# A change to a kernel

A Trainium2 kernel in raw Bass. Each change is traced through the code before it is run; then its result is given, and at the end why.

## The inputs

From the reference program:

~~~python
kernel_name = 'mk_dlrm_tower_d1_rec_r8_f7c4b3'
~~~

The reference program's inputs, by name, type and shape:

~~~text
r_dense_t: float32 [2048, 256]
ids: int32 [2048, 26]
tbl_0: float32 [12500, 64]
tbl_1: float32 [1250, 64]
tbl_2: float32 [125000, 64]
tbl_3: float32 [12500, 64]
tbl_4: float32 [1000, 64]
tbl_5: float32 [12500, 64]
tbl_6: float32 [1000, 64]
tbl_7: float32 [12500, 64]
tbl_8: float32 [125000, 64]
tbl_9: float32 [1000, 64]
tbl_10: float32 [1000, 64]
tbl_11: float32 [1000, 64]
tbl_12: float32 [1000, 64]
tbl_13: float32 [125000, 64]
tbl_14: float32 [12500, 64]
tbl_15: float32 [1250, 64]
tbl_16: float32 [1000, 64]
tbl_17: float32 [1250, 64]
tbl_18: float32 [1250, 64]
tbl_19: float32 [12500, 64]
tbl_20: float32 [12500, 64]
tbl_21: float32 [1000, 64]
tbl_22: float32 [12500, 64]
tbl_23: float32 [1000, 64]
tbl_24: float32 [1250, 64]
tbl_25: float32 [1250, 64]
W_top1: float32 [768, 512]
b_top1: float32 [512]
W_top2: float32 [512, 256]
b_top2: float32 [256]
W_top3: float32 [256, 1]
L0_rec_Wd: float32 [128, 256]
L0_rec_gd: float32 [128]
L0_rec_bd: float32 [128]
L0_rec_Ws: float32 [128, 64]
L0_rec_gs: float32 [128]
L0_rec_bs: float32 [128]
L0_rec_Wsi: float32 [32, 26]
L0_rec_gsi: float32 [32]
L0_rec_bsi: float32 [32]
L0_rec_Wl: float32 [512, 528]
L0_rec_gl: float32 [512]
L0_rec_bl: float32 [512]
~~~

## The kernel

This version passes the check below.

~~~python
from contextlib import ExitStack
import numpy as np
import concourse.bass as bass
from concourse import mybir
F32 = mybir.dt.float32
I32 = mybir.dt.int32
ALU = mybir.AluOpType
ACT = mybir.ActivationFunctionType
AX = mybir.AxisListType
P = 128
B = 2048
NS = 26
D = 64
E = 128
PR = 32
MAXD = 512
KEEP = 384
DD = 256
H1, H2 = 512, 256
EPS = 1e-5
UNIT = 128
NU = B // UNIT
BLK = 64
TILES = BLK * NS // P
COLS = 2 * D
SUP = 256
NSUP = B // SUP
GRP = 16
ZC = PR + 2
C0 = 2
CZ = C0 + ZC
SLOTS = 6
SPAN = ((0, 11, 2, 2), (11, 23, 4, 2), (23, 32, 6, 0))
BASE = (0, 22, 70)
QS = 8
KT1 = (KEEP + DD) // P
EB = 3
DB = 4
GROUPS = ((0, 4), (4, 7), (7, 10), (10, 13))
PIECES = ((0, 2), (2, 4), (4, 6))
HALVES = ((0, 2), (2, 4)), ((4, 6), (6, 7)), ((7, 9), (9, 10)), ((10, 12), (12, 13))
WIDE = 2
TILE = PR * WIDE
ROUNDS = ((0, 4), (4, 8))
NR = len(ROUNDS)
def first_sample(t):
    return P * t // NS
def mix_pieces(h):
    out = []
    for t in range(GRP * NS * h // P, (GRP * NS * (h + 1) - 1) // P + 1):
        lo = max(GRP * h, first_sample(t))
        hi = min(GRP * (h + 1) - 1, (P * t + P - 1) // NS)
        out.append((t, lo, hi - lo + 1))
    return out
TURN_AT, GRAM_AT, SCALE_AT, MIX_AT, PROJ_AT, CHAIN_AT, PROD_AT, ZOUT_AT = 1, 1, 1, 2, 2, 2, 4, 4
XCOL_AT, SUMCOL_AT, MOVE_AT, FLAT_AT, TURNZ_AT, GAINZ_AT = 3, 4, 7, 9, 12, 13
TOP1_AT, TOP2_AT, TOP3_AT = (18, 19, 20), 24, 25
LAST = NSUP - 1
TAIL = 8 * LAST + 7
LAST1_AT, LAST2_AT, LAST3_AT = (TAIL + 7, TAIL + 8), (TAIL + 8, TAIL + 9), (TAIL + 9, TAIL + 10)
RELU1_AT, RELU2_AT = (TAIL + 8, TAIL + 9), (TAIL + 9, TAIL + 10)
STEPS = TAIL + 12
def chunk(s, lag):
    c = s - lag
    return (c // 4, c % 4) if 0 <= c < 4 * NU else None
def unit(s, lag):
    c = s - lag
    return c // 4 if c >= 0 and c % 4 == 0 and c // 4 < NU else None
def sup(s, lag):
    c = s - lag
    return c // 8 if c >= 0 and c % 8 == 0 and c // 8 < NSUP else None
def x_of(s, part):
    if s == part:
        return 0
    i = sup(s, part - 3)
    return i if i else None
def top1_of(s, part):
    if s == TAIL + (4, 4, 5)[part]:
        return LAST - 1
    j = sup(s, TOP1_AT[part])
    return j if j is not None and j < LAST - 1 else None
def top2_of(s):
    if s == TAIL + 6:
        return LAST - 1
    j = sup(s, TOP2_AT)
    return j if j is not None and j < LAST - 1 else None
def top3_of(s):
    if s == TAIL + 7:
        return LAST - 1
    j = sup(s, TOP3_AT)
    return j if j is not None and j < LAST - 1 else None
def col_of(s, lag):
    if s == lag:
        return 0
    u = unit(s, lag - 1)
    return u if u else None
def flat_of(s):
    if s > TAIL:
        return {TAIL + 2: (NU - 2, (0,)), TAIL + 3: (NU - 2, (1, 2)), TAIL + 6: (NU - 1, (0, 1, 2))}.get(s)
    for piece in range(3):
        u = unit(s, FLAT_AT + piece)
        if u is not None:
            return u, (piece,)
    return None
def turn_z_of(s):
    if s > TAIL + 1:
        return {TAIL + 4: NU - 2, TAIL + 7: NU - 1}.get(s)
    return unit(s, TURNZ_AT)
def gains_z_of(s):
    if s > TAIL + 2:
        return {TAIL + 6: NU - 2, TAIL + 8: NU - 1}.get(s)
    return unit(s, GAINZ_AT)
def half_of(s, steps):
    return steps.index(s) if s in steps else None
def dlrm(nc, x_in, out):
    with ExitStack() as ctx:
        def sb(name, shape, dt=F32):
            return ctx.enter_context(nc.sbuf_tensor(name, shape, dt))
        def ps(name):
            return ctx.enter_context(nc.psum_tensor(name, [P, 512], F32))
        def sem(name):
            return ctx.enter_context(nc.semaphore(name))
        ids = sb("ids", [P, NU * 2 * TILES], I32)
        row0 = sb("row0", [P, 2 * TILES], I32)
        eye = sb("eye", [P, P])
        ones = sb("ones", [P, P])
        epsc = sb("epsc", [P, 1])
        wt2 = sb("wt2", [P, E])
        gsb = sb("gsb", [P, E])
        wc2 = sb("wc2", [P, P])
        gram_w = sb("gram_w", [P, P])
        proj = sb("proj", [P, E])
        mixrows = sb("mixrows", [P, TILES, PR])
        mixmask = sb("mixmask", [P, TILES, 6])
        mix_w = sb("mix_w", [P, TILES, 6, PR])
        cvec = sb("cvec", [P, PR])
        biasc = sb("biasc", [P, PR])
        small = sb("small", [P, 24])
        vecs = sb("vecs", [P, 21])
        gscol, gdcol, bdcol, gpcol, bpcol = (vecs[:, c:c + 1] for c in range(5))
        bscol, growcol = vecs[:, 5:6], vecs[:, 20:21]
        glc, blc = vecs[:, 6:9], vecs[:, 9:12]
        b1c, b2c, w3c = vecs[:, 12:16], vecs[:, 16:18], vecs[:, 18:20]
        gq = sb("gq", [P, SLOTS])
        bq = sb("bq", [P, QS])
        wdt = sb("wdt", [P, 2, E])
        wz = sb("wz", [P, SLOTS, MAXD])
        w1 = sb("w1", [P, KT1, H1])
        w2 = sb("w2", [P, 4, H2])
        sel = sb("sel", [P, 4, P])
        emb = sb("emb", [P, EB, TILES, COLS])
        embt = sb("embt", [P, 2, 512])
        prod = sb("prod", [P, TILES, COLS])
        wsib = prod[:, :, :].rearrange("p t c -> p (t c)")[:, 0:PR * NS].rearrange("p (v n) -> p v n", n=NS)
        var = sb("var", [P, 2 * TILES])
        std = sb("std", [P, 2 * TILES])
        us = sb("us", [P, 2, 512])
        tt = sb("tt", [P, 2, UNIT // WIDE, ZC, WIDE])
        sq = sb("sq", [P, 2 * GRP, PR])
        ssum = sb("ssum", [P, 2, 2 * GRP])
        sstd = sb("sstd", [P, 2, 2 * GRP])
        zbig = sb("zbig", [P, 2, WIDE, CZ, 32])
        wfull = sb("wfull", [P, QS, MAXD])
        zs = sb("zs", [P, 4, SLOTS, 32])
        zr = sb("zr", [P, SLOTS, P])
        zt = sb("zt", [P, 3, SUP])
        h1 = sb("h1", [P, 4, SUP])
        h2 = sb("h2", [P, 2, SUP])
        wx = h1[:, 0:2, :].rearrange("p c b -> p (c b)")
        zn = sb("zn", [P, KEEP])
        part = sb("part", [P, MAXD])
        hst = sb("hst", [P, 6])
        hmv = sb("hmv", [P, 2])
        hstd = sb("hstd", [P, 1])
        hrs = sb("hrs", [P, 1])
        dense = sb("dense", [P, DB, 2, SUP])
        xb = sb("xb", [P, 2, E])
        xs = sb("xs", [P, SUP])
        xsum = sb("xsum", [P, 2, 4, 32])
        xst = sb("xst", [P, 2, 6])
        xmv = sb("xmv", [P, 2, 2])
        xstd = sb("xstd", [P, 2])
        xrs = sb("xrs", [P, 2])
        yrow = sb("yrow", [1, SUP])
        bank_t, bank_g, bank_u = ps("bank_t"), ps("bank_g"), ps("bank_u")
        bank_y = [ps("bank_y0"), ps("bank_y1")]
        bank_z = ps("bank_z")
        bank_h, bank_m = ps("bank_h"), ps("bank_m")
        last_banks = (bank_t, bank_u, bank_y[0], bank_y[1])
        ld_ids, ld_small, ld_late, ld_mlp = sem("ld_ids"), sem("ld_small"), sem("ld_late"), sem("ld_mlp")
        ids_ok = sem("ids_ok")
        emb_in = [[sem(f"emb_in{e}_{c}") for c in range(4)] for e in range(EB)]
        dense_in = [sem(f"dense_in{c}") for c in range(DB)]
        pre_v, pre_p, pre_a = sem("pre_v"), sem("pre_p"), sem("pre_a")
        late_v, late_p, part_ok, ones_ok = sem("late_v"), sem("late_p"), sem("part_ok"), sem("ones_ok")
        turned, embt_ok, grammed, prod_ok = sem("turned"), sem("embt_ok"), sem("grammed"), sem("prod_ok")
        var_ok, vclip_ok, std_ok, rstd_ok, scaled = (
            sem("var_ok"), sem("vclip_ok"), sem("std_ok"), sem("rstd_ok"), sem("scaled"))
        mixed, u_ok, projected = sem("mixed"), sem("u_ok"), sem("projected")
        y_ok, sq_ok, ssum_ok, sstd_ok, srs_ok, t_ok = (
            sem("y_ok"), sem("sq_ok"), sem("ssum_ok"), sem("sstd_ok"), sem("srs_ok"), sem("t_ok"))
        xcol_ok, z_done, zc_ok, sumcol_ok = sem("xcol_ok"), sem("z_done"), sem("zc_ok"), sem("sumcol_ok")
        zs_in, zr_ok = [sem("zs_in0"), sem("zs_in1")], sem("zr_ok")
        flat_done, hst_ok, hmv_ok, hstd_ok, hrs_ok, zn_ok = (
            sem("flat_done"), sem("hst_ok"), sem("hmv_ok"), sem("hstd_ok"), sem("hrs_ok"), sem("zn_ok"))
        znt_done, zt_ok = sem("znt_done"), sem("zt_ok")
        top1_done, h1_ok = sem("top1_done"), sem("h1_ok")
        last_done = sem("last_done")
        top2_done, h2_ok, top3_done, y_out = sem("top2_done"), sem("h2_ok"), sem("top3_done"), sem("y_out")
        x_done, xst_ok, xmv_ok, xstd_ok, xrs_ok, xn_ok, xt_done, xs_ok, sx_done, sx_ok = (
            sem("x_done"), sem("xst_ok"), sem("xmv_ok"), sem("xstd_ok"), sem("xrs_ok"), sem("xn_ok"),
            sem("xt_done"), sem("xs_ok"), sem("sx_done"), sem("sx_ok"))
        stored = sem("stored")
        N_SMALL = 9
        N_LATE = 6
        def after(eng, s, value):
            if value > 0:
                eng.wait_ge(s, value)
        def rows_from(b, j, part):
            v0, v1, rows, col = SPAN[part]
            low = TILE * (j // WIDE) + j % WIDE + WIDE * v0
            return zbig[low:low + WIDE * (v1 - v0 - 1) + 1:WIDE, b, j % WIDE, col:col + SLOTS * rows, :]
        def rows_to(j, part):
            v0, v1, rows, col = SPAN[part]
            return zs[BASE[part]:BASE[part] + (v1 - v0) * rows, j]
        block = ctx.enter_context(nc.Block())
        @block.gpsimd
        def _(pool):
            pool.wait_ge(ids_ok, 1)
            for u in range(NU):
                e = u % EB
                for c in range(4):
                    after(pool, mixed, 4 * (u - EB) + min(c + 2, 4))
                    after(pool, turned, 4 * u + c - 1)
                    for part, (t0, t1) in enumerate(HALVES[c]):
                        if part == 1:
                            after(pool, z_done, NR * (4 * u + c - 5) + 1)
                        for t in range(t0, t1):
                            for a in range(2):
                                col = 2 * TILES * u + 2 * t + a
                                pool.indirect_dma_start(
                                    emb[:, e, t, D * a:D * a + D], None, x_in["tables"],
                                    bass.IndirectOffsetOnAxis(ap=ids[:, col:col + 1], axis=0),
                                ).then_inc(emb_in[e][c], 16)
        @block.sync
        def _(sp):
            def load_dense(i):
                after(sp, top1_done, 2 * (i - DB) + 2)
                sp.dma_start(dense[:, i % DB, :, :], x_in["dense"][:, :, SUP * i:SUP * i + SUP]
                             ).then_inc(dense_in[i % DB], 16)
            sp.dma_start(ids[:, :], x_in["ids"]).then_inc(ld_ids, 16)
            sp.dma_start(row0[:, :], x_in["row0"]).then_inc(ld_ids, 16)
            sp.dma_start(wt2[0:D, :], x_in["wst"]).then_inc(ld_small, 16)
            sp.dma_start(wt2[D:P, :], x_in["wst"]).then_inc(ld_small, 16)
            sp.dma_start(eye[:, :], x_in["eye"]).then_inc(ld_small, 16)
            sp.dma_start(gsb[:, :], x_in["gs"].partition_broadcast(P)).then_inc(ld_small, 16)
            sp.dma_start(vecs[:, :], x_in["vecs"]).then_inc(ld_small, 16)
            sp.dma_start(wdt[:, :, :], x_in["wdt"]).then_inc(ld_small, 16)
            sp.dma_start(mixrows[:, :, :], x_in["mixrows"]).then_inc(ld_small, 16)
            sp.dma_start(mixmask[:, :, :], x_in["mixmask"]).then_inc(ld_small, 16)
            sp.dma_start(wsib, x_in["wsi"].partition_broadcast(P)).then_inc(ld_small, 16)
            load_dense(0)
            sp.dma_start(wfull[:, :, :], x_in["wfull"]).then_inc(ld_late, 16)
            sp.dma_start(bq[:, :], x_in["bq"]).then_inc(ld_late, 16)
            sp.dma_start(wz[:, :, :], x_in["wrows"]).then_inc(ld_late, 16)
            sp.dma_start(gq[:, :], x_in["gq"]).then_inc(ld_late, 16)
            sp.dma_start(wx, x_in["wx"]).then_inc(ld_late, 16)
            sp.dma_start(sel[:, :, :], x_in["sel"]).then_inc(ld_late, 16)
            for i in range(1, DB):
                load_dense(i)
            sp.dma_start(w1[:, :, :], x_in["w1"]).then_inc(ld_mlp, 16)
            sp.dma_start(w2[:, :, :], x_in["w2"]).then_inc(ld_mlp, 16)
            def move_products(u):
                sp.wait_ge(zc_ok, 4 * NR * (u + 1))
                sp.wait_ge(sumcol_ok, u + 1)
                after(sp, zr_ok, u)
                for j in range(4 if u < NU - 1 else 2):
                    for part in range(3):
                        sp.dma_start(rows_to(j, part), rows_from(u % 2, j, part)).then_inc(zs_in[u % 2], 16)
            for s in range(STEPS):
                u = unit(s, MOVE_AT)
                if u is not None:
                    move_products(u)
                i = sup(s, TOP2_AT)
                if i is not None and i + DB < NSUP:
                    load_dense(i + DB)
            sp.wait_ge(stored, 16 * NSUP)
        @block.tensor
        def _(pe):
            pe.wait_ge(pre_v, 3)
            pe.transpose(bank_t[:, 0:P], wt2[:, :], eye[:, :]).then_inc(pre_p, 1)
            pe.wait_ge(pre_a, 1)
            pe.matmul(bank_u[:, 0:D], wc2[:, :], wc2[:, 0:D], start=True, stop=True).then_inc(pre_p, 1)
            pe.wait_ge(pre_a, 3)
            def turn(u, k):
                e, (t0, t1) = u % EB, GROUPS[k]
                pe.wait_ge(emb_in[e][k], 16 * 2 * (t1 - t0) * (u // EB + 1))
                after(pe, embt_ok, 4 * u + k)
                after(pe, zc_ok, NR * (4 * u + k - 3))
                for t in range(t0, t1):
                    mm = pe.transpose(bank_t[:, P * (t - t0):P * (t - t0) + P], emb[:, e, t, :], eye[:, :])
                mm.then_inc(turned, 1)
            def gram(u, k):
                t0, t1 = GROUPS[k]
                pe.wait_ge(embt_ok, 4 * u + k + 1)
                after(pe, scaled, 4 * u + k)
                for t in range(t0, t1):
                    o = P * (t - t0)
                    mm = pe.matmul(bank_g[:, o:o + P], embt[:, k % 2, o:o + P], gram_w[:, :],
                                   start=True, stop=True)
                mm.then_inc(grammed, 1)
            def mix(u, h):
                e = u % EB
                pieces = mix_pieces(h)
                if u == 0 and h == 0:
                    pe.wait_ge(pre_v, 9)
                pe.wait_ge(scaled, 4 * u + h + 1)
                after(pe, u_ok, 4 * u + h)
                for c, (t, lo, cnt) in enumerate(pieces):
                    o = PR * (lo - GRP * h)
                    w0 = PR * (lo - first_sample(t))
                    mm = pe.matmul(
                        bank_u[:, o:o + PR * cnt], emb[:, e, t, :],
                        mix_w[:, t, :, :].rearrange("p s v -> p (s v)")[:, w0:w0 + PR * cnt],
                        start=(c == 0), stop=(c == len(pieces) - 1), skip_group_check=True)
                mm.then_inc(mixed, 1)
            def project(u, h):
                pe.wait_ge(u_ok, 4 * u + h + 1)
                after(pe, y_ok, 2 * (4 * u + h))
                for a in range(2):
                    q = slice(D * a, D * a + D)
                    mm = pe.matmul(bank_y[a][:, :], proj[q, :], us[q, h % 2, :], start=True, stop=True)
                mm.then_inc(projected, 1)
            def products(u, h, i):
                if i == 0:
                    pe.wait_ge(t_ok, 4 * u + h + 1)
                    pe.wait_ge(xcol_ok, u + 1)
                after(pe, zc_ok, NR * (4 * u + h))
                o_bank = (bank_z, bank_t)[i]
                g0, g1 = ROUNDS[i]
                for g in range(g0, g1):
                    for q in range(4 // WIDE):
                        o = ZC * WIDE * (g - g0)
                        some = tt[:, u % 2, 4 // WIDE * (8 * h + g) + q, :, :].rearrange("p c w -> p (c w)")
                        mm = pe.matmul(o_bank[TILE * q:TILE * q + TILE, o:o + ZC * WIDE],
                                       some[:, C0 * WIDE:ZC * WIDE], some, start=True, stop=True)
                mm.then_inc(z_done, 1)
            def flat(u, piece):
                s0, s1 = PIECES[piece]
                if piece == 0:
                    pe.wait_ge(zr_ok, u + 1)
                    after(pe, zt_ok, u)
                    if u == 0:
                        pe.wait_ge(late_v, 7)
                for s in range(s0, s1):
                    mm = pe.matmul(bank_h[:, :], zr[:, s, :], wz[:, s, :],
                                   start=(s == 0), stop=(s == SLOTS - 1))
                if s1 == SLOTS:
                    mm.then_inc(flat_done, 1)
            def turn_z(u):
                pe.wait_ge(zn_ok, u + 1)
                for c in range(3):
                    mm = pe.transpose(bank_h[:, P * c:P * c + P], zn[:, P * c:P * c + P], eye[:, :])
                mm.then_inc(znt_done, 1)
            def top1(j, piece):
                if piece == 0:
                    pe.wait_ge(zt_ok, 2 * j + 2)
                    pe.wait_ge(sx_ok, min(j + 3, NSUP))
                    after(pe, y_out, j)
                    if j == 0:
                        pe.wait_ge(ld_mlp, 32)
                if piece == 2:
                    pe.wait_ge(h1_ok, 2 * j + 1)
                for c in ((0,), (1,), (2, 3))[piece]:
                    for t in (3, 4, 0, 1, 2):
                        rhs = zt[:, t, :] if t < 3 else dense[:, j % DB, t - 3, :]
                        mm = pe.matmul(bank_m[:, SUP * (c % 2):SUP * (c % 2) + SUP],
                                       w1[:, t, P * c:P * c + P], rhs, start=(t == 3), stop=(t == 2))
                if piece > 0:
                    mm.then_inc(top1_done, 1)
            def open_last():
                pe.wait_ge(y_ok, 8 * NU)
                pe.wait_ge(zc_ok, 4 * NR * NU)
                for c in range(4):
                    for t in (3, 4):
                        pe.matmul(last_banks[c][:, 0:UNIT], w1[:, t, P * c:P * c + P],
                                  dense[:, LAST % DB, t - 3, UNIT:2 * UNIT], start=(t == 3), stop=False)
            def last1(a):
                cols = slice(UNIT * a, UNIT * a + UNIT)
                pe.wait_ge(zt_ok, NU - 1 + a)
                if a == 0:
                    pe.wait_ge(scaled, 4 * NU)
                for c in range(4):
                    if a == 0:
                        o, first = bank_g[:, UNIT * c:UNIT * c + UNIT], (3, 4)
                    else:
                        o, first = last_banks[c][:, 0:UNIT], ()
                    for t in first + (0, 1, 2):
                        rhs = zt[:, t, cols] if t < 3 else dense[:, LAST % DB, t - 3, cols]
                        mm = pe.matmul(o, w1[:, t, P * c:P * c + P], rhs, start=(t == 3), stop=(t == 2))
                    if a == 1:
                        mm.then_inc(last_done, 1)
                if a == 0:
                    mm.then_inc(top1_done, 1)
            def last2(a):
                cols = slice(UNIT * a, UNIT * a + UNIT)
                pe.wait_ge(h1_ok, 2 * LAST + 1 + a)
                o = bank_h if a else bank_m
                if a == 0:
                    pe.wait_ge(y_out, LAST)
                else:
                    pe.wait_ge(zt_ok, NU)
                for c in range(2):
                    for t in range(4):
                        mm = pe.matmul(o[:, UNIT * c:UNIT * c + UNIT], w2[:, t, P * c:P * c + P],
                                       h1[:, t, cols], start=(t == 0), stop=(t == 3))
                mm.then_inc(top2_done, 1)
            def last3(a):
                cols = slice(UNIT * a, UNIT * a + UNIT)
                pe.wait_ge(h2_ok, LAST + 1 + a)
                pe.wait_ge(t_ok, 4 * NU)
                pe.wait_ge(zc_ok, 4 * NR * NU)
                for c in range(2):
                    mm = pe.matmul(bank_z[0:1, cols], w3c[:, c:c + 1], h2[:, c, cols],
                                   start=(c == 0), stop=(c == 1))
                mm.then_inc(top3_done, 1)
            def top2(j):
                pe.wait_ge(h1_ok, 2 * j + 2)
                pe.wait_ge(sx_ok, min(j + 4, NSUP))
                after(pe, y_out, j)
                for c in range(2):
                    for t in range(4):
                        mm = pe.matmul(bank_m[:, SUP * c:SUP * c + SUP], w2[:, t, P * c:P * c + P],
                                       h1[:, t, :], start=(t == 0), stop=(t == 3))
                mm.then_inc(top2_done, 1)
            def top3(j):
                pe.wait_ge(h2_ok, j + 1)
                for c in range(2):
                    mm = pe.matmul(bank_m[0:1, 0:SUP], w3c[:, c:c + 1], h2[:, c, :],
                                   start=(c == 0), stop=(c == 1))
                mm.then_inc(top3_done, 1)
            def dense_x(i):
                pe.wait_ge(dense_in[i % DB], 16 * (i // DB + 1))
                after(pe, sx_ok, i)
                after(pe, h1_ok, 2 * (i - 2))
                for a in range(2):
                    for c in range(2):
                        mm = pe.matmul(bank_m[:, E * a:E * a + E], dense[:, i % DB, c, P * a:P * a + P],
                                       wdt[:, c, :], start=(c == 0), stop=(c == 1))
                mm.then_inc(x_done, 1)
            def turn_x(i):
                pe.wait_ge(xn_ok, 2 * i + 2)
                for a in range(2):
                    mm = pe.transpose(bank_m[:, P * a:P * a + P], xb[:, a, :], eye[:, :])
                mm.then_inc(xt_done, 1)
            def sum_x(i):
                pe.wait_ge(xs_ok, i + 1)
                pe.matmul(bank_m[:, SUP:2 * SUP], ones[:, :], xs[:, :], start=True, stop=True
                          ).then_inc(sx_done, 1)
            def late(s):
                if s == 4:
                    pe.wait_ge(late_v, 2)
                    pe.matmul(bank_h[:, :], sel[:, 0, :], part[:, :], start=True, stop=True).then_inc(late_p, 1)
                if s == 5:
                    pe.wait_ge(late_v, 4)
                    pe.matmul(bank_h[:, :], sel[:, 1, :], part[:, :], start=True, stop=True).then_inc(late_p, 1)
                if s == 6:
                    pe.wait_ge(late_v, 5)
                    pe.matmul(bank_h[:, :], sel[:, 2, :], part[:, :], start=True, stop=True).then_inc(late_p, 1)
                if s == 7:
                    pe.wait_ge(late_v, 6)
                    pe.matmul(bank_h[:, :], sel[:, 3, :], wx, start=True, stop=True).then_inc(late_p, 1)
            for s in range(STEPS):
                c = chunk(s, TURN_AT)
                if c:
                    turn(*c)
                c = chunk(s, MIX_AT)
                if c:
                    mix(*c)
                c = chunk(s, GRAM_AT)
                if c:
                    gram(*c)
                c = chunk(s, PROJ_AT)
                if c:
                    project(*c)
                pd = chunk(s, PROD_AT)
                if pd:
                    products(*pd, 0)
                    products(*pd, 1)
                for piece in range(3):
                    j = top1_of(s, piece)
                    if j is not None:
                        top1(j, piece)
                uf = flat_of(s)
                if uf:
                    for piece in uf[1]:
                        flat(uf[0], piece)
                j = top2_of(s)
                if j is not None:
                    top2(j)
                if s == TAIL + 6:
                    open_last()
                i = x_of(s, 0)
                if i is not None:
                    dense_x(i)
                i = x_of(s, 1)
                if i is not None:
                    turn_x(i)
                i = x_of(s, 2)
                if i is not None:
                    sum_x(i)
                u = turn_z_of(s)
                if u is not None:
                    turn_z(u)
                j = top3_of(s)
                if j is not None:
                    top3(j)
                a = half_of(s, LAST1_AT)
                if a is not None:
                    last1(a)
                a = half_of(s, LAST2_AT)
                if a is not None:
                    last2(a)
                a = half_of(s, LAST3_AT)
                if a is not None:
                    last3(a)
                late(s)
        @block.scalar
        def _(act):
            A = nc.scalar.activation
            act.wait_ge(pre_p, 1)
            act.copy(wc2[:, :], bank_t[:, 0:P]).then_inc(pre_a, 1)
            act.wait_ge(pre_p, 2)
            act.wait_ge(ones_ok, 1)
            act.mul(gram_w[0:D, 0:D], bank_u[0:D, 0:D], 1.0 / E).then_inc(pre_a, 1)
            act.mul(gram_w[D:P, D:P], bank_u[D:P, 0:D], 1.0 / E).then_inc(pre_a, 1)
            def rows_out(u, k):
                act.wait_ge(turned, 4 * u + k + 1)
                after(act, grammed, 4 * u + k - 1)
                w = P * (GROUPS[k][1] - GROUPS[k][0])
                act.copy(embt[:, k % 2, 0:w], bank_t[:, 0:w]).then_inc(embt_ok, 1)
            def root_e(u, k):
                act.wait_ge(vclip_ok, 4 * u + k + 1)
                c = slice(2 * GROUPS[k][0], 2 * GROUPS[k][1])
                A(std[:, c], var[:, c], ACT.Sqrt).then_inc(std_ok, 1)
            def mixed_out(u, h):
                act.wait_ge(mixed, 4 * u + h + 1)
                after(act, projected, 4 * u + h - 1)
                act.copy(us[:, h % 2, :], bank_u[:, :]).then_inc(u_ok, 1)
            def squares(u, h, a):
                act.wait_ge(y_ok, 2 * (4 * u + h) + a + 1)
                if a == 0:
                    after(act, ssum_ok, 4 * u + h)
                n = GRP // WIDE
                q0 = n * (2 * h + a)
                A(sq[:, GRP * a:GRP * a + GRP, :].rearrange("p (q w) v -> p q v w", w=WIDE),
                  tt[:, u % 2, q0:q0 + n, C0:ZC, :], ACT.Square).then_inc(sq_ok, 1)
            def root_s(u, h):
                act.wait_ge(ssum_ok, 4 * u + h + 1)
                A(sstd[:, h % 2, :], ssum[:, h % 2, :], ACT.Sqrt, bias=epsc[:, 0:1], scale=1.0 / PR
                  ).then_inc(sstd_ok, 1)
            def products_out(u, h, i):
                act.wait_ge(z_done, NR * (4 * u + h) + i + 1)
                if h == 0 and i == 0:
                    after(act, zs_in[u % 2], 12 * 16 * (u // 2))
                g0, g1 = ROUNDS[i]
                act.copy(zbig[:, u % 2, :, C0:CZ, 8 * h + g0:8 * h + g1],
                         (bank_z, bank_t)[i][:, 0:ZC * WIDE * (g1 - g0)].rearrange("p (g c w) -> p w c g", c=ZC, w=WIDE)
                         ).then_inc(zc_ok, 1)
            def z_rows(u):
                act.wait_ge(zs_in[u % 2], 12 * 16 * (u // 2 + 1))
                after(act, flat_done, u)
                act.copy(zr[:, :, :].rearrange("p s (j g) -> p s j g", j=4),
                         zs[:, :, :, :].rearrange("p j s g -> p s j g")).then_inc(zr_ok, 1)
            def xcol(u):
                act.wait_ge(xs_ok, u // 2 + 1)
                after(act, z_done, 4 * NR * (u - 1))
                act.copy(tt[:, u % 2, :, 0, :],
                         xs[:, UNIT * (u % 2):UNIT * (u % 2) + UNIT].rearrange("p (q w) -> p q w", w=WIDE)
                         ).then_inc(xcol_ok, 1)
            def place_sum_x(u):
                act.wait_ge(sx_ok, u // 2 + 1)
                after(act, zs_in[u % 2], 12 * 16 * (u // 2))
                for q in range(4 // WIDE):
                    rows = slice(TILE * q, TILE * q + TILE)
                    ins = act.copy(zbig[rows, u % 2, :, 0, :], xsum[rows, u % 2, WIDE * q:WIDE * q + WIDE, :])
                ins.then_inc(sumcol_ok, 1)
            def root_x(i):
                act.wait_ge(xmv_ok, i + 1)
                A(xstd[:, :], xmv[:, :, 1], ACT.Sqrt, bias=epsc[:, 0:1]).then_inc(xstd_ok, 1)
            def gains_x(i):
                act.wait_ge(xt_done, i + 1)
                after(act, sx_done, i)
                after(act, xcol_ok, 2 * i)
                A(xs[:, :].rearrange("p (a g j) -> p a j g", a=2, j=4),
                  bank_m[:, 0:SUP].rearrange("p (a j g) -> p a j g", a=2, j=4),
                  ACT.Identity, scale=gdcol, bias=bdcol).then_inc(xs_ok, 1)
            def sum_x_out(i):
                act.wait_ge(sx_done, i + 1)
                after(act, sumcol_ok, 2 * i)
                act.copy(xsum[:, :, :, :], bank_m[:, SUP:2 * SUP].rearrange("p (a g j) -> p a j g", a=2, j=4)
                         ).then_inc(sx_ok, 1)
            def root_h(u):
                act.wait_ge(hmv_ok, u + 1)
                A(hstd[:, :], hmv[:, 1:2], ACT.Sqrt, bias=epsc[:, 0:1]).then_inc(hstd_ok, 1)
            def gains_z(u):
                act.wait_ge(znt_done, u + 1)
                if u % 2 == 0:
                    after(act, top1_done, u)
                for c in range(3):
                    ins = A(zt[:, c, P * (u % 2):P * (u % 2) + P], bank_h[:, P * c:P * c + P], ACT.Identity,
                            scale=glc[:, c:c + 1], bias=blc[:, c:c + 1])
                ins.then_inc(zt_ok, 1)
            def relu1(j, pair):
                act.wait_ge(top1_done, 2 * j + pair + 1)
                if pair == 0:
                    after(act, top2_done, j)
                for c in (2 * pair, 2 * pair + 1):
                    ins = A(h1[:, c, :], bank_m[:, SUP * (c % 2):SUP * (c % 2) + SUP],
                            ACT.Relu, bias=b1c[:, c:c + 1])
                ins.then_inc(h1_ok, 1)
            def last_relu1(a):
                cols = slice(UNIT * a, UNIT * a + UNIT)
                if a == 0:
                    act.wait_ge(top1_done, 2 * LAST + 1)
                    act.wait_ge(top2_done, LAST)
                for c in range(4):
                    if a == 1:
                        act.wait_ge(last_done, c + 1)
                    o = last_banks[c][:, 0:UNIT] if a else bank_g[:, UNIT * c:UNIT * c + UNIT]
                    ins = A(h1[:, c, cols], o, ACT.Relu, bias=b1c[:, c:c + 1])
                ins.then_inc(h1_ok, 1)
            def last_relu2(a):
                cols = slice(UNIT * a, UNIT * a + UNIT)
                act.wait_ge(top2_done, LAST + 1 + a)
                act.wait_ge(top3_done, LAST)
                o = bank_h if a else bank_m
                for c in range(2):
                    ins = A(h2[:, c, cols], o[:, UNIT * c:UNIT * c + UNIT], ACT.Relu, bias=b2c[:, c:c + 1])
                ins.then_inc(h2_ok, 1)
            def last_store():
                act.wait_ge(top3_done, LAST + 2)
                act.wait_ge(stored, 16 * LAST)
                act.copy(yrow[:, :], bank_z[0:1, 0:SUP]).then_inc(y_out, 1)
                act.wait_ge(y_out, LAST + 1)
                act.dma_start(out[:, SUP * LAST:SUP * LAST + SUP], yrow[:, :]).then_inc(stored, 16)
            def move_rest():
                act.wait_ge(zc_ok, 4 * NR * NU)
                act.wait_ge(sumcol_ok, NU)
                act.wait_ge(zr_ok, NU - 1)
                for j in range(2, 4):
                    for part in range(3):
                        act.dma_start(rows_to(j, part), rows_from((NU - 1) % 2, j, part)
                                      ).then_inc(zs_in[(NU - 1) % 2], 16)
            def relu2(j):
                act.wait_ge(top2_done, j + 1)
                after(act, top3_done, j)
                for c in range(2):
                    ins = A(h2[:, c, :], bank_m[:, SUP * c:SUP * c + SUP], ACT.Relu,
                            bias=b2c[:, c:c + 1])
                ins.then_inc(h2_ok, 1)
            def store_y(j):
                act.wait_ge(top3_done, j + 1)
                after(act, stored, 16 * j)
                act.copy(yrow[:, :], bank_m[0:1, 0:SUP]).then_inc(y_out, 1)
                act.wait_ge(y_out, j + 1)
                act.dma_start(out[:, SUP * j:SUP * j + SUP], yrow[:, :]).then_inc(stored, 16)
            for s in range(STEPS):
                c = chunk(s, GRAM_AT)
                if c:
                    rows_out(*c)
                c = chunk(s, PROJ_AT)
                if c:
                    mixed_out(*c)
                c = chunk(s - 1, CHAIN_AT)
                if c:
                    root_s(*c)
                u = unit(s - 2, MOVE_AT)
                if u is not None:
                    z_rows(u)
                u = gains_z_of(s)
                if u is not None and u != NU - 2:
                    gains_z(u)
                j = top1_of(s, 2)
                if j is not None:
                    relu1(j, 0)
                j = top1_of(s - 1, 2)
                if j is not None:
                    relu1(j, 1)
                j = top2_of(s - 1)
                if j is not None:
                    relu2(j)
                j = top3_of(s - 1)
                if j is not None:
                    store_y(j)
                a = half_of(s, RELU1_AT)
                if a is not None:
                    last_relu1(a)
                a = half_of(s, RELU2_AT)
                if a is not None:
                    last_relu2(a)
                if s == TAIL + 11:
                    last_store()
                i = x_of(s - 1, 1)
                if i is not None:
                    gains_x(i)
                i = x_of(s - 1, 2)
                if i is not None:
                    sum_x_out(i)
                u = turn_z_of(s)
                if u is not None:
                    root_h(u)
                i = x_of(s, 1)
                if i is not None:
                    root_x(i)
                pj, se, pd = chunk(s, CHAIN_AT), chunk(s, SCALE_AT), chunk(s, ZOUT_AT)
                if se:
                    root_e(*se)
                if pd:
                    products_out(*pd, 0)
                    products_out(*pd, 1)
                if pj:
                    squares(*pj, 0)
                    squares(*pj, 1)
                if pd == (NU - 1, 3):
                    move_rest()
                u = col_of(s, XCOL_AT)
                if u is not None:
                    xcol(u)
                u = col_of(s, SUMCOL_AT)
                if u is not None:
                    place_sum_x(u)
                if gains_z_of(s) == NU - 2:
                    gains_z(NU - 2)
        @block.vector
        def _(dve):
            TT = dve.tensor_tensor
            dve.memset(epsc[:, :], EPS)
            dve.memset(ones[:, :], 1.0)
            dve.memset(gram_w[:, :], 0.0)
            dve.memset(zs[:, :, :, :], 0.0)
            dve.memset(zbig[:, :, :, 1, :], 1.0)
            dve.memset(tt[:, :, :, 1, :], 1.0).then_inc(ones_ok, 1)
            dve.wait_ge(ld_ids, 32)
            drawn = ids[:, :].rearrange("p (u c) -> p u c", c=2 * TILES)
            TT(drawn, drawn,
               row0[:, :].unsqueeze(1).broadcast_to([P, NU, 2 * TILES]), ALU.add).then_inc(ids_ok, 1)
            dve.wait_ge(ld_small, 16 * N_SMALL)
            dve.wait_ge(ones_ok, 1)
            dve.tensor_reduce(small[:, 0:1], wt2[:, :], AX.X, ALU.add).then_inc(pre_v, 1)
            dve.wait_ge(pre_v, 1)
            dve.tensor_scalar(small[:, 1:2], small[:, 0:1], 1.0 / E, None, ALU.mult).then_inc(pre_v, 1)
            dve.wait_ge(pre_v, 2)
            dve.tensor_scalar(wt2[:, :], wt2[:, :], small[:, 1:2], None, ALU.subtract).then_inc(pre_v, 1)
            dve.wait_ge(pre_v, 3)
            TT(proj[:, :], wt2[:, :], gsb[:, :], ALU.mult)
            dve.tensor_reduce(small[:, 2:2 + TILES], mixrows[:, :, :], AX.X, ALU.add).then_inc(pre_v, 1)
            dve.tensor_reduce(cvec[:, :], wsib, AX.X, ALU.add).then_inc(pre_v, 1)
            dve.wait_ge(pre_v, 5)
            dve.scalar_tensor_tensor(out=mixrows[:, :, :],
                                     in0=small[:, 2:2 + TILES].unsqueeze(2).broadcast_to([P, TILES, PR]),
                                     scalar=-1.0 / PR, in1=mixrows[:, :, :], op0=ALU.mult, op1=ALU.add
                                     ).then_inc(pre_v, 1)
            dve.tensor_reduce(small[:, 16:17], cvec[:, :], AX.X, ALU.add).then_inc(pre_v, 1)
            dve.wait_ge(pre_v, 7)
            dve.scalar_tensor_tensor(out=biasc[:, :], in0=small[:, 16:17].broadcast_to([P, PR]),
                                     scalar=-1.0 / PR, in1=cvec[:, :], op0=ALU.mult, op1=ALU.add
                                     ).then_inc(pre_v, 1)
            for s in range(6):
                ins = TT(mix_w[:, :, s, :], mixrows[:, :, :],
                         mixmask[:, :, s:s + 1].broadcast_to([P, TILES, PR]), ALU.mult)
            ins.then_inc(pre_v, 1)
            dve.wait_ge(pre_v, 9)
            dve.tensor_scalar(biasc[:, :], biasc[:, :], bscol, None, ALU.mult).then_inc(pre_v, 1)
            def late(s):
                if s == 3:
                    dve.wait_ge(ld_late, 16 * N_LATE)
                    dve.tensor_scalar(part[:, :], wfull[:, 0, :], bq[:, 0:1], None, ALU.mult).then_inc(part_ok, 1)
                    for q in range(1, QS):
                        dve.wait_ge(part_ok, q)
                        dve.scalar_tensor_tensor(out=part[:, :], in0=wfull[:, q, :], scalar=bq[:, q:q + 1],
                                                 in1=part[:, :], op0=ALU.mult, op1=ALU.add).then_inc(part_ok, 1)
                    dve.wait_ge(part_ok, QS)
                    dve.tensor_scalar(small[:, 18:19], bpcol, E / 2.0, None, ALU.mult).then_inc(late_v, 1)
                    dve.tensor_scalar(sel[:, 0:2, :], sel[:, 0:2, :], gpcol, None, ALU.mult)
                    dve.tensor_scalar(sel[:, 3, :], sel[:, 3, :], bpcol, None, ALU.mult)
                    dve.tensor_scalar(gq[:, :], gq[:, :], growcol, None, ALU.mult).then_inc(late_v, 1)
                if s == 4:
                    dve.wait_ge(late_v, 2)
                    dve.tensor_scalar(sel[:, 2, :], sel[:, 2, :], small[:, 18:19], None, ALU.mult)
                    for q in range(SLOTS):
                        ins = dve.tensor_scalar(wz[:, q, :], wz[:, q, :], gq[:, q:q + 1], None, ALU.mult)
                    ins.then_inc(late_v, 1)
                if s in (5, 6, 7, 8):
                    q = (3, 1, 1, 0)[s - 5]
                    dve.wait_ge(late_v, s - 2)
                    dve.wait_ge(late_p, s - 4)
                    TT(wz[:, q, :], wz[:, q, :], bank_h[:, :], ALU.add).then_inc(late_v, 1)
            def times_e(u, k):
                t0, t1 = GROUPS[k]
                dve.wait_ge(grammed, 4 * u + k + 1)
                TT(prod[:, t0:t1, :].rearrange("p t c -> p (t c)"), bank_g[:, 0:COLS * (t1 - t0)],
                   emb[:, u % EB, t0:t1, :].rearrange("p t c -> p (t c)"), ALU.mult).then_inc(prod_ok, 1)
            def reduce_e(u, k):
                t0, t1 = GROUPS[k]
                c = slice(2 * t0, 2 * t1)
                dve.wait_ge(prod_ok, 4 * u + k + 1)
                dve.tensor_reduce(var[:, c], prod[:, t0:t1, :].rearrange("p t (a d) -> p (t a) d", a=2), AX.X,
                                  ALU.add).then_inc(var_ok, 1)
                dve.wait_ge(var_ok, 4 * u + k + 1)
                dve.tensor_scalar(var[:, c], var[:, c], 0.0, EPS, ALU.max, ALU.add).then_inc(vclip_ok, 1)
            def scale_e(u, k):
                t0, t1 = GROUPS[k]
                dve.wait_ge(std_ok, 4 * u + k + 1)
                rstd = bank_g[:, 0:2 * (t1 - t0)]
                dve.reciprocal(rstd, std[:, 2 * t0:2 * t1]).then_inc(rstd_ok, 1)
                dve.wait_ge(rstd_ok, 4 * u + k + 1)
                rows = emb[:, u % EB, t0:t1, :].rearrange("p t (a d) -> p (t a) d", a=2)
                TT(rows, rows, rstd.unsqueeze(2).broadcast_to([P, 2 * (t1 - t0), D]), ALU.mult
                   ).then_inc(scaled, 1)
            def add_bias(u, h):
                dve.wait_ge(projected, 4 * u + h + 1)
                if h == 0:
                    after(dve, z_done, 4 * NR * (u - 1))
                if u == 0 and h == 0:
                    dve.wait_ge(pre_v, 10)
                n = GRP // WIDE
                for a in range(2):
                    q0 = n * (2 * h + a)
                    TT(tt[:, u % 2, q0:q0 + n, C0:ZC, :],
                       bank_y[a][:, :].rearrange("p (q w v) -> p q v w", w=WIDE, v=PR),
                       biasc[:, :].unsqueeze(1).unsqueeze(3).broadcast_to([P, n, PR, WIDE]), ALU.add
                       ).then_inc(y_ok, 1)
            def sum_s(u, h):
                dve.wait_ge(sq_ok, 2 * (4 * u + h) + 2)
                dve.tensor_reduce(ssum[:, h % 2, :], sq[:, :, :], AX.X, ALU.add).then_inc(ssum_ok, 1)
            def scale_t(u, h):
                dve.wait_ge(sstd_ok, 4 * u + h + 1)
                after(dve, zc_ok, NR * (4 * u + h))
                srs = bank_z[:, 512 - 2 * GRP:512]
                dve.reciprocal(srs, sstd[:, h % 2, :]).then_inc(srs_ok, 1)
                dve.wait_ge(srs_ok, 4 * u + h + 1)
                n = 2 * GRP // WIDE
                y = tt[:, u % 2, n * h:n * h + n, C0:ZC, :]
                TT(y, y, srs.rearrange("p (q w) -> p q w", w=WIDE).unsqueeze(2).broadcast_to([P, n, PR, WIDE]),
                   ALU.mult).then_inc(t_ok, 1)
            def stats_x(i):
                dve.wait_ge(x_done, i + 1)
                for a in range(2):
                    ins = dve.bn_stats(xst[:, a, :], bank_m[:, E * a:E * a + E])
                ins.then_inc(xst_ok, 1)
                dve.wait_ge(xst_ok, i + 1)
                for a in range(2):
                    ins = dve.bn_aggr(xmv[:, a, :], xst[:, a, :])
                ins.then_inc(xmv_ok, 1)
            def norm_x(i):
                dve.wait_ge(xstd_ok, i + 1)
                dve.reciprocal(xrs[:, :], xstd[:, :]).then_inc(xrs_ok, 1)
                dve.wait_ge(xrs_ok, i + 1)
                after(dve, xt_done, i)
                for a in range(2):
                    dve.tensor_scalar(xb[:, a, :], bank_m[:, E * a:E * a + E], xmv[:, a, 0:1], xrs[:, a:a + 1],
                                      ALU.subtract, ALU.mult).then_inc(xn_ok, 1)
            def stats_h(u):
                dve.wait_ge(flat_done, u + 1)
                dve.bn_stats(hst[:, :], bank_h[:, :]).then_inc(hst_ok, 1)
                dve.wait_ge(hst_ok, u + 1)
                dve.bn_aggr(hmv[:, :], hst[:, :]).then_inc(hmv_ok, 1)
            def norm_h(u):
                dve.wait_ge(hstd_ok, u + 1)
                dve.reciprocal(hrs[:, :], hstd[:, :]).then_inc(hrs_ok, 1)
                dve.wait_ge(hrs_ok, u + 1)
                after(dve, znt_done, u)
                dve.tensor_scalar(zn[:, :], bank_h[:, 0:KEEP], hmv[:, 0:1], hrs[:, :],
                                  ALU.subtract, ALU.mult).then_inc(zn_ok, 1)
            for s in range(STEPS):
                c = chunk(s - 2, CHAIN_AT)
                if c:
                    scale_t(*c)
                c = chunk(s - 1, CHAIN_AT)
                if c:
                    sum_s(*c)
                late(s)
                u = turn_z_of(s)
                if u is not None:
                    stats_h(u)
                i = x_of(s, 1)
                if i is not None:
                    stats_x(i)
                pj, se = chunk(s, CHAIN_AT), chunk(s, SCALE_AT)
                if se:
                    times_e(*se)
                    reduce_e(*se)
                if u is not None:
                    norm_h(u)
                if i is not None:
                    norm_x(i)
                if pj:
                    add_bias(*pj)
                if se:
                    scale_e(*se)
def order():
    g, j = np.divmod(np.arange(UNIT), 4)
    return (UNIT * np.arange(NU)[:, None] + 32 * j + g).reshape(-1)
def kernel(**inputs):
    import concourse.bacc as bacc
    from concourse.bass_utils import run_bass_kernel_spmd
    g = {k: np.asarray(v) for k, v in inputs.items()}
    tables = [g[f"tbl_{f}"] for f in range(NS)]
    at = order()
    by_unit = g["ids"][at].reshape(NU, 4, 2, GRP, NS).transpose(0, 2, 1, 3, 4)
    row = np.arange(BLK * NS).reshape(TILES, P).T
    starts = np.concatenate([[0], np.cumsum([t.shape[0] for t in tables])[:-1]]).astype(np.int32)
    first = np.array([first_sample(t) for t in range(TILES)])
    p, q = np.meshgrid(np.arange(PR), np.arange(PR), indexing="ij")
    hi, lo = np.maximum(p, q) + 1, np.minimum(p, q) + 1
    wl = np.concatenate([g["L0_rec_Wl"], np.zeros((MAXD, 1), np.float32)], axis=1).T
    pair = np.where(p == q, wl.shape[0] - 1, hi * (hi - 1) // 2 + lo)
    wfull = wl[pair].reshape(PR, 4, QS, MAXD).transpose(1, 0, 2, 3).reshape(P, QS, MAXD)
    vec = np.concatenate([np.repeat(np.arange(v0, v1), rows) for v0, v1, rows, _ in SPAN])
    run = np.concatenate([np.tile(np.arange(rows), v1 - v0) for v0, v1, rows, _ in SPAN])
    col0 = np.concatenate([np.full((v1 - v0) * rows, c) for v0, v1, rows, c in SPAN])
    spare = P - len(vec)
    vec, run, col0 = (np.concatenate([a, np.full(spare, x)])[:, None] for a, x in ((vec, 0), (run, 0), (col0, 99)))
    col = col0 + SLOTS * run + np.arange(SLOTS)[None, :]
    other = np.clip(col - 4, 0, PR - 1)
    mixed = (col >= 4) & (col - 4 < vec)
    none = wl.shape[0] - 1
    of_x = np.arange(PR) * (np.arange(PR) + 1) // 2
    wrows = wl[np.where(mixed, pair[vec, other], np.where(col == 2, of_x[vec], none))]
    gq = np.where(mixed, g["L0_rec_gsi"][other], np.float32(1.0))
    wx = np.zeros((P, MAXD), np.float32)
    wx[0:PR] = wl[of_x]
    sel = np.zeros((P, 4, P), np.float32)
    for v in range(PR):
        part = [v0 <= v < v1 for v0, v1, _, _ in SPAN].index(True)
        sel[v::PR, 0 if part == 2 else 1, BASE[part] + (v - SPAN[part][0]) * SPAN[part][2]] = 1.0
        sel[v::PR, 2, BASE[2]] = 1.0
        sel[v, 3, BASE[2]] = 1.0
    dense_t = g["r_dense_t"].T
    w1 = g["W_top1"]
    w1 = np.concatenate([w1[0:KEEP], w1[MAXD:MAXD + DD]], axis=0)
    def tiles_of(w):
        return w.reshape(w.shape[0] // P, P, w.shape[1]).transpose(1, 0, 2)
    def cols(v, n):
        return v.reshape(n, P).T
    def four(v):
        return np.tile(v, 4)[:, None]
    def by_quadrant(v):
        return np.repeat(v.reshape(4, QS), PR, axis=0)
    vecs = [g["L0_rec_gs"][:, None], g["L0_rec_gd"][:, None], g["L0_rec_bd"][:, None],
            four(g["L0_rec_gsi"]), four(g["L0_rec_bsi"]), g["L0_rec_bs"][:, None],
            cols(g["L0_rec_gl"][0:KEEP], 3), cols(g["L0_rec_bl"][0:KEEP], 3),
            cols(g["b_top1"], 4), cols(g["b_top2"], 2), cols(g["W_top3"][:, 0], 2),
            g["L0_rec_gsi"][vec[:, 0]][:, None]]
    arrays = {
        "tables": np.concatenate(tables, axis=0),
        "ids": by_unit.reshape(NU, 2, TILES, P).transpose(3, 0, 2, 1).reshape(P, NU * 2 * TILES),
        "row0": np.repeat(starts[row % NS], 2, axis=1),
        "eye": np.eye(P, dtype=np.float32),
        "wst": g["L0_rec_Ws"].T,
        "gs": g["L0_rec_gs"],
        "vecs": np.concatenate(vecs, axis=1),
        "wdt": tiles_of(g["L0_rec_Wd"].T),
        "mixrows": g["L0_rec_Wsi"].T[row % NS],
        "mixmask": (row // NS - first[None, :])[:, :, None] == np.arange(6),
        "wsi": g["L0_rec_Wsi"],
        "wfull": wfull,
        "wrows": wrows,
        "wx": wx,
        "gq": gq,
        "bq": by_quadrant(g["L0_rec_bsi"]),
        "sel": sel,
        "w1": tiles_of(w1),
        "w2": tiles_of(g["W_top2"]),
        "dense": tiles_of(dense_t),
    }
    arrays["mixmask"] = arrays["mixmask"].astype(np.float32)
    nc = bacc.Bacc("TRN2", target_bir_lowering=False, num_devices=1)
    aps, feed = {}, {}
    for name, a in arrays.items():
        a = np.ascontiguousarray(a)
        feed[f"in_{name}"] = a
        aps[name] = nc.dram_tensor(f"in_{name}", a.shape, mybir.dt.from_np(a.dtype), kind="ExternalInput").ap()
    out = nc.dram_tensor("out_y", (1, B), F32, kind="ExternalOutput").ap()
    dlrm(nc, aps, out)
    res = run_bass_kernel_spmd(nc, [feed], core_ids=[0])
    return res.results[0]["out_y"].reshape(B, 1)
~~~

## The check

Each version is built for the chip and then run in the instruction-level simulator with its race detector on. The run must end, and the outputs must be finite and agree with the reference within bounds. A version can fail by a data race, a semaphore race, a deadlock, NaN or inf, wrong values, a read of memory that it has not written, or a refusal by the build. The simulator fills memory that was never written with NaN and refuses most reads of bytes that still belong to an earlier tile.

## Change 1, to the kernel above

~~~diff
--- before.py
+++ after.py
@@ -336,6 +336,8 @@
                     pe.wait_ge(t_ok, 4 * u + h + 1)
                     pe.wait_ge(xcol_ok, u + 1)
                 after(pe, zc_ok, NR * (4 * u + h))
+                if i == 1:
+                    pe.wait_ge(embt_ok, min(4 * u + h + 4, 4 * NU))
                 o_bank = (bank_z, bank_t)[i]
                 g0, g1 = ROUNDS[i]
                 for g in range(g0, g1):
@@ -477,16 +479,16 @@
                 c = chunk(s, MIX_AT)
                 if c:
                     mix(*c)
+                pd = chunk(s, PROD_AT)
+                if pd:
+                    products(*pd, 0)
+                    products(*pd, 1)
                 c = chunk(s, GRAM_AT)
                 if c:
                     gram(*c)
                 c = chunk(s, PROJ_AT)
                 if c:
                     project(*c)
-                pd = chunk(s, PROD_AT)
-                if pd:
-                    products(*pd, 0)
-                    products(*pd, 1)
                 for piece in range(3):
                     j = top1_of(s, piece)
                     if j is not None:
~~~

### Trace

1. Hunk 1: `products(u, h, 1)` gains `pe.wait_ge(embt_ok, min(4 * u + h + 4, 4 * NU))`, a PE wait before writing `bank_t`. Hunk 2 moves both `products` calls from after `gram` and `project` to directly after `mix`. Hunk 3 removes them from the old place. No buffer, shape, index or increment changes. Banks touched: `bank_z`, `bank_t`; semaphores: `t_ok`, `xcol_ok`, `zc_ok`, `embt_ok`, `z_done`.

2. Count of the new wait. At step s, `turn` handles chunk s-1 and `products` handles c = 4u+h = s-4. ACT's `rows_out` reads `bank_t` and adds one to `embt_ok` per chunk, so chunk s-1 = c+3 is read out at value c+4. s=4: value 4, chunk 3. s=30: c=26, value 30, chunk 29. s=64: c=60, value 64, chunk 63. s=65..67: no `turn`, and min gives 64, all that ever arrives. The value is neither short nor unreachable.

3. Is `bank_t` overwritten while ACT reads it? Round 1 writes columns 0..271 (ZC*WIDE*4 = 34*2*4). Formerly `gram` waited on the same value, `embt_ok` 4u+k+1 = s. Now the new line does so before the first matmul. The increment sits on the copy itself, so it fires on completion, as the Trainium skill's PSUM page requires.

4. Does the next `turn` overwrite products that are not copied out? At step s+1 it handles chunk s and waits `zc_ok` >= NR*(s-3) = 2(c+1), both copies of chunk c. That wait is unchanged.

5. Does `bank_z` lose a guard? Round 0 writes columns 0..271. DVE writes `srs` at 480..511 and reads it in the multiply carrying `t_ok`; `products` waits `t_ok` c+1, so that access is over. The next `scale_t` waits `zc_ok` 2(c+1), after both ACT copies. Waits belonging to `gram` (`scaled`) and `project` (`y_ok`) guard `bank_g` and `bank_y`, untouched by products.

6. Are operands ready? The `tt` columns from 2 come through `t_ok`; column 0 through `xcol_ok` u+1; column 1's memset increments `ones_ok`, which DVE itself waits for before the work leading to `t_ok`. None of these came through gram or project.

7. Could PE at step s wait on something that needs gram of step s? `t_ok` s-3 comes from `scale_t(s-4)`, the first DVE item of step s, ahead of `stats_x` and `times_e`. It needs DVE step s-1 finished: `scale_e(s-2)` and `add_bias(s-3)`, fed by gram(s-2) and project(s-3) in PE step s-1. It also needs `sstd_ok` from ACT `root_s(s-4)` in step s-1 and `zc_ok` 2(s-4) from `products_out(s-5)` in step s-1. All are earlier.

8. And `embt_ok` s? `rows_out(s-1)` opens ACT step s and waits `turned` s (PE has already issued it) and `grammed` s-2, gram through chunk s-3. ACT step s-1 must end: `squares(s-3)` needs the `add_bias` fed by project(s-3), again PE step s-1. For s=4: `xcol(0)` in ACT step 3 needs `xs_ok` 1 from ACT step 2. No cycle.

9. The tail: at s=67 c=63; ACT reaches `products_out` after `root_h(14)`, whose `hmv_ok` comes from DVE `stats_h(14)`, queued behind `scale_t(63)`. `flat(14)` was issued at steps 65 and 66. `move_rest` waits 128 on `zc_ok` and 15 on `zr_ok`; `z_rows(14)` is at step 65. That closes too.

10. Does any reader of `z_done` take it as proof that gram or project finished? Pool pairs it with `mixed` and `turned`; reuse of `emb` rests on `mixed`, which implies `scaled`. `add_bias` uses it for products reading `tt`, `xcol` likewise. `rows_out` uses `grammed` for `embt`, `mixed_out` uses `projected` for `us`, `open_last` waits `y_ok` 128 and `zc_ok` 128. Pool's value 2(g-5)+1 is met at PE step g-1, before turn(g) at g+1.

11. Semaphore race: `embt_ok` still has only ACT's ordered copies as increments, and nothing clears it.

12. Weighing: no fault was found. The riskiest access is round 1 writing `bank_t` ahead of gram, closed by the wait on `embt_ok` at c+4. The forecast is a pass.

Verdict before the run: it passes the check (chance of passing: 96 in 100).

### Result

The version passed the check. It also gave the right result on a Trainium2 chip.

## Why change 1 passed

A near version failed with a data race:

~~~text
PsumBankConflict: PSUM bank conflict (core 0): PE WRITE(bank_u) and the earlier Activation READ(bank_u) both use PSUM bank 2, partitions 0-31, and nothing orders them: the earlier instruction is Activation instruction #22 and engine PE is only synchronized with Activation instructions through #21.
Prior Instruction I-4688 : ACT TensorCopy wait:S[projected]>=1 out=[dt.float32@us_set:[[1024, 128], [1, 512]]] in=[dt.float32@bank_u_set:[[512, 128], [1, 512]]]  update:S[u_ok]++1
[cut]
~~~

From that version to this one (the hunks that bear on the fault; 4 others are left out):

~~~diff
--- before.py
+++ after.py
@@ -40,7 +40,7 @@
 PIECES = ((0, 2), (2, 4), (4, 6))
 HALVES = ((0, 2), (2, 4)), ((4, 6), (6, 7)), ((7, 9), (9, 10)), ((10, 12), (12, 13))
-WIDE = 4
+WIDE = 2
 TILE = PR * WIDE
-ROUNDS = ((0, 3), (3, 6), (6, 8))
+ROUNDS = ((0, 4), (4, 8))
 NR = len(ROUNDS)
 def first_sample(t):
@@ -338,5 +337,7 @@
                     pe.wait_ge(xcol_ok, u + 1)
                 after(pe, zc_ok, NR * (4 * u + h))
-                o_bank = (bank_z, bank_t, bank_u)[i]
+                if i == 1:
+                    pe.wait_ge(embt_ok, min(4 * u + h + 4, 4 * NU))
+                o_bank = (bank_z, bank_t)[i]
                 g0, g1 = ROUNDS[i]
                 for g in range(g0, g1):
@@ -479,11 +480,11 @@
                 if c:
                     mix(*c)
+                pd = chunk(s, PROD_AT)
+                if pd:
+                    products(*pd, 0)
+                    products(*pd, 1)
                 c = chunk(s, GRAM_AT)
                 if c:
                     gram(*c)
-                pd = chunk(s, PROD_AT)
-                if pd:
-                    for i in range(NR):
-                        products(*pd, i)
                 c = chunk(s, PROJ_AT)
                 if c:
~~~

Round 1 of `products` writes columns 0 to 271 of `bank_t`. At step 4, for chunk 0, `turn` has just filled that bank for chunk 3, and ACT's `rows_out` must read it first. While `products` stood after `gram`, the wait inside `gram` on `embt_ok` 4 ordered this. The change issues `products` ahead of `gram`, and the new `pe.wait_ge(embt_ok, min(4 * u + h + 4, 4 * NU))` gives the same value, 4.

The near version shows what a missing wait of this kind does. It had a third round in `bank_u`, with `products` ahead of `project`. The named ACT copy waits for `projected` 1, so it is `mixed_out` of chunk 2, which brings `u_ok` to 3. PE first waits for 3 in `project`, after the write. That PE was synchronized only through #21 fits the `embt_ok` wait in `gram`; the pairing with that copy is likely. In the passing kernel `products` uses only `bank_z` and `bank_t`, so its position ahead of `project` exposes nothing in `bank_u`.

The deciding rule is in the message and in the Trainium skill's PSUM page: two engines on one bank and quadrant need an order between them. This version without the new wait: not run.

The trace in hindsight. Step 3 decided it: the new wait replaces the order that `gram` gave before the write into `bank_t`. Its value was recounted as 4 at step 4, 30 at step 30 and 64 from step 64 on. `bank_z` columns 480 to 511, the thresholds of 128, and `flat(14)` at steps 65 and 66 also agree with the code. Step 1 miscounts the diff: it has two hunks, and the second both adds and removes the `products` calls. This changes nothing in the argument. Steps 7 to 9 asked whether the earlier wait could close a cycle; the run ended, which settles that doubt. The chip run gave the right result too. No step rested on left-out lines.

To carry over. When PE work that writes a PSUM bank is moved ahead of other PE calls, list the waits inside the calls it passes, and check that each read or write of that bank by another engine that they ordered is still ordered before the first write, as the `embt_ok` wait with the same count does here.
